# A change to a kernel

A Trainium2 kernel in Tile for eight cores. Each change is traced through the code before it is run; then its result is given, and at the end why.

## The inputs

From the reference program:

~~~python
kernel_name = 'mk_prb_d1_jaxref_r4_d62a74'
_drawn_inputs = setup_float32
def setup_float32(seed: int=0):
    np.random.seed(seed)
    _w = jnp.asarray
    def _L0_attn_setup():
        import jax, jax.numpy as jnp
        import numpy as np
        B, N, D = (4, 1024, 256)
        H, F = (16, 64)
        HD = D // H
        EPS_ATTN = 1e-08
        EPS_LN = 1e-05
        def _layernorm(x, gamma, beta):
            mu = jnp.mean(x, axis=-1, keepdims=True)
            var = jnp.var(x, axis=-1, keepdims=True)
            return (x - mu) * jax.lax.rsqrt(var + EPS_LN) * gamma + beta
        key = jax.random.key(0)
        ks = jax.random.split(key, 10)
        def kaiming(k, shape):
            fan_in = shape[1]
            return jax.random.normal(k, shape, jnp.float32) * jnp.sqrt(2.0 / fan_in)
        pm = jax.random.normal(ks[0], (H, HD, F), jnp.float32)
        return {'x': jax.random.normal(ks[1], (B, N, D), jnp.float32), 'proj': pm, 'w_qkv': kaiming(ks[2], (3 * D, D)), 'w_out': kaiming(ks[3], (D, D)), 'b_out': jnp.zeros((D,), jnp.float32), 'gamma': jnp.ones((D,), jnp.float32), 'beta': jnp.zeros((D,), jnp.float32), 'w1': kaiming(ks[4], (4 * D, D)), 'b1': jnp.zeros((4 * D,), jnp.float32), 'w2': kaiming(ks[5], (D, 4 * D)), 'b2': jnp.zeros((D,), jnp.float32)}
    _L0_attn_in = _L0_attn_setup()
    def _L0_ffn_setup():
        import jax, jax.numpy as jnp
        import numpy as np
        LN_EPS = 0.001
        EPS = 1e-05
        QB = 128.0
        def ste_round(x):
            return x + jax.lax.stop_gradient(jnp.round(x) - x)
        key = jax.random.key(0)
        k1, k2 = jax.random.split(key)
        x = jax.random.normal(k1, (4, 2048, 256), dtype=jnp.float32)
        weight = jax.random.normal(k2, (256, 256), dtype=jnp.float32) * 0.02
        ln_gamma = jnp.ones((256,), dtype=jnp.float32)
        ln_beta = jnp.zeros((256,), dtype=jnp.float32)
        return {'x': x, 'weight': weight, 'ln_gamma': ln_gamma, 'ln_beta': ln_beta}
    _L0_ffn_in = _L0_ffn_setup()
    _d = {'L0_attn_x': _L0_attn_in['x'], 'L0_attn_proj': _L0_attn_in['proj'], 'L0_attn_w_qkv': _L0_attn_in['w_qkv'], 'L0_attn_w_out': _L0_attn_in['w_out'], 'L0_attn_b_out': _L0_attn_in['b_out'], 'L0_attn_gamma': _L0_attn_in['gamma'], 'L0_attn_beta': _L0_attn_in['beta'], 'L0_attn_w1': _L0_attn_in['w1'], 'L0_attn_b1': _L0_attn_in['b1'], 'L0_attn_w2': _L0_attn_in['w2'], 'L0_attn_b2': _L0_attn_in['b2'], 'L0_ffn_weight': _L0_ffn_in['weight'], 'L0_ffn_ln_gamma': _L0_ffn_in['ln_gamma'], 'L0_ffn_ln_beta': _L0_ffn_in['ln_beta']}
    _x0 = _d['L0_attn_x']
    _d['L0_attn_x'] = jax.random.normal(jax.random.fold_in(jax.random.key(0), 1), (8, 2048, 256), dtype=_x0.dtype)
    del _x0
    return _d
def setup_float32(seed=0):
    import zlib
    import numpy as np
    out = dict(_drawn_inputs(seed))
    spreads = {'L0_attn_b_out': (0.0, 0.1),
     'L0_attn_gamma': (1.0, 0.2),
     'L0_attn_beta': (0.0, 0.1),
     'L0_attn_b1': (0.0, 0.1),
     'L0_attn_b2': (0.0, 0.1),
     'L0_ffn_ln_gamma': (1.0, 0.6),
     'L0_ffn_ln_beta': (0.0, 0.73)}
    factors = {'L0_attn_proj': 8.607}
    for name, (base, spread) in spreads.items():
        noise = np.random.default_rng([zlib.crc32(name.encode()), seed]).standard_normal(out[name].shape)
        drawn = base * np.exp(spread * noise) if base else spread * noise
        out[name] = jnp.asarray(drawn.astype(out[name].dtype))
    for name, factor in factors.items():
        out[name] = (out[name] * factor).astype(out[name].dtype)
    return out
def setup_inputs():
    return {k: jnp.asarray(v).astype(jnp.bfloat16) for k, v in setup_float32(0).items()}
~~~

## The kernel

This version passes the check below. Lines that stand in the diff are not repeated here, as marked.

~~~python
import numpy as np
import ml_dtypes
from concourse import bass, mybir
from concourse import libnrt
from concourse.kernels.custom_comms.mesh import tile_mesh_allgather_device
F32 = mybir.dt.float32
BF = mybir.dt.bfloat16
ACT = mybir.ActivationFunctionType
ALU = mybir.AluOpType
AX = mybir.AxisListType
GROUPS = [list(range(8))]
def input_shard_spec():
    return {"L0_attn_x": (("core_a", "core_b", "hbm"), None, None)}
def _consts():
    c = np.zeros((128, 128 + 128 + 34), np.float32)
    p = np.arange(128)
    c[:, 0:128] = np.eye(128)
    c[:, 128:256] = ((p[:, None] // 16) % 2) == (np.arange(128)[None] // 64)
    c[:, 256:290] = (p[:, None] // 64) == (np.arange(34)[None] // 17)
    return c.astype(ml_dtypes.bfloat16)
def gather0(tc, land, piece, store):
    routes = {}
    for a in range(128):
        arm = libnrt.ArmIdentity(a, n=128)
        src = libnrt.logical_to_physical_core_id(arm.logical, 0, trn_type="TRN2")
        dst = libnrt.logical_to_physical_core_id(arm.logical - arm.logical % 8, 0, trn_type="TRN2")
        routes[arm.logical] = (dst % 8, libnrt.get_dma_mask_from_physical(src, dst))
    with tc.collective(replica_groups=GROUPS, shared_outs=[land[:]], sems=1, alternate_barrier_sems=True) as c:
        for arm in tc.SwitchCoreId([mybir.EngineType.Pool, mybir.EngineType.SP], n=128):
            pid, mask = routes[arm.logical]
            rank = arm.logical % 8
            c.remote_dma(land[:, rank, :], piece, remote_sem=c.sems[0], pid=pid, routing_id=arm.pa.rid, dma_engine_mask=mask)
            if rank == 0:
                total = sum(bin(routes[arm.logical + r][1]).count("1") for r in range(8))
                c.wait_inc(c.sems[0], total, acquire=[land[:]])
                store()
def kernel(tc, ins, outs):
    nc = tc.nc
    V, S, T, G, SP = nc.vector, nc.scalar, nc.tensor, nc.gpsimd, nc.sync
# ... lines 40 to 58 stand in the diff
        SP.dma_start(out=xs[:, 0:4, :], in_=xv[:, 0:4, :])
        SP.dma_start(out=cc[:], in_=nc.inline_tensor(_consts(), name="kconsts")[:, :])
        ident = cc[:, 0:128]
        maskP = cc[:, 128:256]
        mask34 = cc[:, 256:290]
        wqraw = wk.tile([128, 8, 512], BF, name="hT")
        wqkv = wqraw[:].rearrange("p a b -> p (a b)")[:, 0:1536].rearrange("p (o c) -> p o c", o=6)
        S.dma_start(out=wqkv, in_=ins["L0_attn_w_qkv"].rearrange("(o p) c -> p o c", p=128))
        for g in range(1, NG):
            SP.dma_start(out=xs[:, 4 * g:4 * g + 4, :], in_=xv[:, 4 * g:4 * g + 4, :])
        pj = cst.tile([128, 2, 64], BF, name="pj")
        S.dma_start(out=pj[:], in_=ins["L0_attn_proj"].rearrange("(o h) d f -> (h d) o f", o=2))
        rows = cst.tile([16, 128], BF, name="rows")
        SP.dma_start(out=rows[0:8, :], in_=ins["L0_attn_b1"].rearrange("(o p) -> o p", p=128))
        SP.dma_start(out=rows[8:10, :], in_=ins["L0_attn_beta"].rearrange("(o p) -> o p", p=128))
        SP.dma_start(out=rows[10:12, :], in_=ins["L0_attn_gamma"].rearrange("(o p) -> o p", p=128))
        SP.dma_start(out=rows[12:14, :], in_=ins["L0_ffn_ln_gamma"].rearrange("(o p) -> o p", p=128))
        SP.dma_start(out=rows[14:16, :], in_=ins["L0_ffn_ln_beta"].rearrange("(o p) -> o p", p=128))
        wout = cst.tile([128, 2, 256], BF, name="wout")
        SP.dma_start(out=wout[:], in_=ins["L0_attn_w_out"].rearrange("(o p) c -> p o c", p=128))
        wf = cst.tile([128, 2, 256], BF, name="wf")
        SP.dma_start(out=wf[:], in_=ins["L0_ffn_weight"].rearrange("(o p) c -> p o c", p=128))
        wraw = wk.tile([128, 8, 512], BF, name="hT")
        wrawf = wraw[:].rearrange("p a b -> p (a b)")
        w1 = wrawf[:, 0:2048].rearrange("p (o c) -> p o c", o=8)
        SP.dma_start(out=w1, in_=ins["L0_attn_w1"].rearrange("(o p) c -> p o c", p=128))
        w2 = wrawf[:, 2048:4096].rearrange("p (o c) -> p o c", o=2)
        SP.dma_start(out=w2, in_=ins["L0_attn_w2"].rearrange("(o p) c -> p o c", p=128))
        gam_b = cst.tile([128, 256], BF, name="gam_b")
        SP.dma_start(out=gam_b[:], in_=ins["L0_attn_gamma"].rearrange("(o d) -> o d", o=1).broadcast_to([128, 256]))
        brow = cst.tile([1, 3, 256], BF, name="brow")
        SP.dma_start(out=brow[:, 0, :], in_=ins["L0_attn_b_out"].rearrange("(o d) -> o d", o=1))
        SP.dma_start(out=brow[:, 1, :], in_=ins["L0_attn_beta"].rearrange("(o d) -> o d", o=1))
        SP.dma_start(out=brow[:, 2, :], in_=ins["L0_attn_b2"].rearrange("(o d) -> o d", o=1))
        ones = cst.tile([128, 512], BF, name="ones")
        G.memset(ones[:], 1.0)
        onesf = cst.tile([128, 128], F32, name="onesf")
        G.memset(onesf[:], 1.0)
        nhalf = cst.tile([128, 16], F32, name="nhalf")
        G.memset(nhalf[:], -0.5)
        identf = cst.tile([128, 128], F32, name="identf")
        G.tensor_copy(identf[:], ident)
        vx = cst.tile([128, 16, 8, 34], BF, name="vx")
        vflat = vx[:].rearrange("p t c j -> p (t c j)").rearrange("p (n s) -> p n s", s=17)
        G.memset(vflat[:, :, 16:17], 1.0)
        def rstd_of(dst, src, eps, n):
# ... lines 105 to 146 stand in the diff
            V.tensor_scalar(out=wb[:, 1:2], in0=wb[:, 0:1], scalar1=1e-5, scalar2=0.5, op0=ALU.add, op1=ALU.mult)
            V.tensor_scalar(out=wb[:, 2:3], in0=wb[:, 1:2], scalar1=-1.0, scalar2=None, op0=ALU.mult)
            wneg = cst.tile([128, 2, 256], BF, name="wneg")
            V.tensor_scalar(out=wq[:], in0=wf[:], scalar1=wb[:, 1:2], scalar2=None, op0=ALU.is_gt)
# ... lines 151 to 406 stand in the diff
~~~

## The check

Each version is built for the chip and then run in the instruction-level simulator with its race detector on. The run must end, and the outputs must be finite and agree with the reference within bounds. A version can fail by a data race, a semaphore race, a deadlock, NaN or inf, wrong values, a read of memory that it has not written, or a refusal by the build. The simulator fills memory that was never written with NaN and refuses most reads of bytes that still belong to an earlier tile. Tile gives a tile its slot at its first write; tiles of one tag take their slots in the order in which the code first writes them, while other ready work may be reordered; a deadlock over slots is found when the kernel is built.

## Change 1, to the kernel above

~~~diff
--- before.py
+++ after.py
@@ -40,19 +40,22 @@
     x = ins["L0_attn_x"]
     out = outs[0]
     NG = 4
+    ET = mybir.EngineType
+    MANUAL = {ET.PE, ET.Activation, ET.DVE}
     with (
         tc.sbuf_pool(name="cst", bufs=1) as cst,
         tc.sbuf_pool(name="wk", bufs=2) as wk,
         tc.sbuf_pool(name="sm", bufs=3) as sm,
-        tc.psum_pool(name="ps", bufs=2) as ps,
-        tc.psum_pool(name="ps1", bufs=1) as ps1,
+        tc.psum_pool(name="ps", bufs=1) as ps,
     ):
-        def big():
-            return ps.tile([128, 1024], F32, name="big")
-        def mm():
-            return ps.tile([128, 512], F32, name="mm", bufs=3)
+        def rt():
+            return ps.tile([128, 512], F32, name="r", bufs=4)
+        def ht():
+            return ps.tile([128, 512], F32, name="h", bufs=2)
+        def att():
+            return ps.tile([128, 512], F32, name="at")
         def tp():
-            return ps1.tile([128, 1024], BF, name="tp")
+            return ps.tile([128, 1024], BF, name="tp")
         xs = cst.tile([128, 16, 256], BF, name="xs")
         xv = x[0].rearrange("(p t) d -> p t d", p=128)
         cc = cst.tile([128, 290], BF, name="cc")
@@ -105,42 +108,159 @@
             tmp = sm.tile([128, n], F32, name=f"rt{n}")
             V.tensor_scalar(out=tmp[:], in0=src, scalar1=eps, scalar2=None, op0=ALU.add)
             G.tensor_tensor(out=dst, in0=tmp[:], in1=nhalf[:, 0:n], op=ALU.pow)
-        unit = [0]
-        def feat(src):
-            u = unit[0]
-            unit[0] += 1
-            xb = wk.tile([128, 1024], BF, name="xb", bufs=3)
-            if u % 4 == 3:
-                V.tensor_copy(xb[:], src)
-            else:
-                S.copy(xb[:], src)
-            e = wk.tile([128, 1024], BF, name="e", bufs=3)
-            V.tensor_scalar(out=e[:], in0=xb[:], scalar1=0.0, scalar2=None, op0=ALU.min)
-            S.activation(e[:], e[:], ACT.Exp)
-            return e, xb
-        def transpose_w(dst, blocks):
-            for b0 in range(0, len(blocks), 8):
-                part = blocks[b0:b0 + 8]
-                t = tp()
-                for i, s in enumerate(part):
-                    T.transpose(t[:, i * 128:(i + 1) * 128], s, ident)
-                V.tensor_copy(dst[:, b0 * 128:(b0 + len(part)) * 128], t[:, 0:len(part) * 128])
+        def transpose_w(dst, part):
+            t = tp()
+            for i, s in enumerate(part):
+                T.transpose(t[:, i * 128:(i + 1) * 128], s, ident)
+            V.tensor_copy(dst, t[:, 0:len(part) * 128])
+        def transpose_tok(dst, src):
+            t = tp()
+            for k in range(2):
+                for j in range(4):
+                    T.transpose(t[:, k * 512 + j * 128:k * 512 + (j + 1) * 128], src[:, j, k * 128:(k + 1) * 128], ident)
+            V.tensor_copy(dst[:].rearrange("p k n -> p (k n)"), t[:])
         wqkvT = cst.tile([128, 2, 768], BF, name="wqkvT")
-        transpose_w(wqkvT[:].rearrange("p k o -> p (k o)"),
-                    [wqkv[:, o, k * 128:(k + 1) * 128] for k in range(2) for o in range(6)])
         pbd = cst.tile([128, 2, 128], BF, name="pbd")
-        for o in range(2):
-            V.tensor_tensor(out=pbd[:, o, :].rearrange("p (h f) -> p h f", h=2),
-                            in0=pj[:, o, :].unsqueeze(1).broadcast_to([128, 2, 64]),
-                            in1=maskP.rearrange("p (h f) -> p h f", h=2), op=ALU.mult)
+        cols = cst.tile([128, 16], F32, name="cols")
+        betac = cst.tile([128, 2], BF, name="betac")
+        wq = cst.tile([128, 2, 256], BF, name="wq")
+        gb = cst.tile([128, 4], F32, name="gb")
+        xn = cst.tile([128, 16, 256], BF, name="xn")
+        z = cst.tile([128, 16, 256], BF, name="z")
+        xby = cst.tile([128, 16, 256], BF, name="xby")
+        mv = cst.tile([128, 16, 2], F32, name="mv")
+        rs = cst.tile([128, 16], F32, name="rs")
+        nmr = cst.tile([128, 16], F32, name="nmr")
+        s2 = cst.tile([128, 16], F32, name="s2")
+        n2 = cst.tile([128, 16], F32, name="n2")
+        xfT = cst.tile([128, 2, 2048], BF, name="xfT")
+        amx = cst.tile([128, 4], F32, name="amx")
+        kvm = cst.tile([128, 8, 34], BF, name="kvm")
+        amine = cst.tile([128, 1], F32, name="amine")
+        aall = cst.tile([128, 8, 1], F32, name="aall")
+        bnd = cst.tile([128, 2], F32, name="bnd")
+        woutT = cst.tile([128, 2, 256], BF, name="woutT")
+        w2T = cst.tile([128, 8, 256], BF, name="w2T")
+        w1g = cst.tile([128, 2, 1024], BF, name="w1g")
+        b1c = cst.tile([128, 8], F32, name="b1c")
+        dg = cst.tile([128, 2, 128], BF, name="dg")
+        b2r = cst.tile([1, 256], BF, name="b2r")
+        xnTs, kTs, qTs, qfs = {}, {}, {}, {}
+        def w_first():
+            flat = wqkvT[:].rearrange("p k o -> p (k o)")
+            blocks = [wqkv[:, o, k * 128:(k + 1) * 128] for k in range(2) for o in range(6)]
+            transpose_w(flat[:, 0:1024], blocks[0:8])
+            transpose_w(flat[:, 1024:1536], blocks[8:12])
+            for o in range(2):
+                V.tensor_tensor(out=pbd[:, o, :].rearrange("p (h f) -> p h f", h=2),
+                                in0=pj[:, o, :].unsqueeze(1).broadcast_to([128, 2, 64]),
+                                in1=maskP.rearrange("p (h f) -> p h f", h=2), op=ALU.mult)
+        def ln_stat(g):
+            sl = slice(4 * g, 4 * g + 4)
+            st = sm.tile([128, 4, 6], F32, name="st")
+            for j in range(4):
+                V.bn_stats(st[:, j, :], xs[:, 4 * g + j, :])
+            for j in range(4):
+                V.bn_aggr(mv[:, 4 * g + j, :], st[:, j, :])
+            rstd_of(rs[:, sl], mv[:, sl, 1], 1e-5, 4)
+        def ln_apply(g):
+            sl = slice(4 * g, 4 * g + 4)
+            V.scalar_tensor_tensor(out=nmr[:, sl], in0=mv[:, sl, 0], scalar=-1.0, in1=rs[:, sl], op0=ALU.mult, op1=ALU.mult)
+            for j in range(4):
+                t = 4 * g + j
+                V.tensor_scalar(out=xn[:, t, :], in0=xs[:, t, :], scalar1=rs[:, t:t + 1], scalar2=nmr[:, t:t + 1],
+                                op0=ALU.mult, op1=ALU.add)
+        def prep_T(g):
+            xnTs[g] = wk.tile([128, 2, 512], BF, name="xnT")
+            transpose_tok(xnTs[g], xn[:, 4 * g:4 * g + 4, :])
+        def prep_kq(dst, g, base):
+            for o in range(2):
+                m = ht()
+                for k in range(2):
+                    T.matmul(m[:], wqkvT[:, k, base + o * 128:base + (o + 1) * 128], xnTs[g][:, k, :], start=(k == 0), stop=(k == 1))
+                S.copy(dst[:, o, :], m[:])
+        def prep_k(g):
+            kTs[g] = wk.tile([128, 2, 512], BF, name="kT")
+            prep_kq(kTs[g], g, 256)
+        def prep_q(g):
+            qTs[g] = wk.tile([128, 2, 512], BF, name="qT", bufs=4)
+            prep_kq(qTs[g], g, 0)
+        def prep_v(g):
+            for jj in range(2):
+                m = ht()
+                for j in range(2):
+                    for k in range(2):
+                        T.matmul(m[:, j * 256:(j + 1) * 256], xnTs[g][:, k, (2 * jj + j) * 128:(2 * jj + j + 1) * 128],
+                                 wqkvT[:, k, 512:768], start=(k == 0), stop=(k == 1))
+                t = 4 * g + 2 * jj
+                S.copy(vflat[:, t * 16:(t + 2) * 16, 0:16], m[:].rearrange("p (n s) -> p n s", s=16))
+        units = {}
+        def feat_mm(u):
+            g, jj = divmod(u, 2)
+            b = [rt() for _ in range(4)]
+            for j in range(2):
+                for o in range(2):
+                    for r in range(4):
+                        c0 = (j * 2 + o) * 128
+                        tok = (2 * jj + j) * 128
+                        T.matmul(b[r][:, c0:c0 + 128], kTs[g][32 * r:32 * r + 32, o, tok:tok + 128], pbd[32 * r:32 * r + 32, o, :],
+                                 start=True, stop=True)
+            units[u] = b
+        def feat_ew(u):
+            b = units[u]
+            parts = []
+            for i in range(2):
+                xb = wk.tile([128, 1024], BF, name="xb", bufs=3)
+                S.copy(xb[:, 0:512], b[2 * i][:])
+                (V.tensor_copy if i else S.copy)(xb[:, 512:1024], b[2 * i + 1][:])
+                e = wk.tile([128, 1024], BF, name="e", bufs=4)
+                V.tensor_scalar(out=e[:], in0=xb[:], scalar1=0.0, scalar2=None, op0=ALU.min)
+                rl = wk.tile([128, 1024], BF, name="rl", bufs=4)
+                V.tensor_scalar(out=rl[:], in0=xb[:], scalar1=0.0, scalar2=None, op0=ALU.max)
+                S.activation(e[:], e[:], ACT.Exp)
+                parts.append((e, rl))
+            units[u] = parts
+        def kv_mm(u):
+            for i in range(2):
+                for j in range(2):
+                    t = 2 * u + j
+                    for o in range(2):
+                        for r in (2 * i, 2 * i + 1):
+                            c = o * 4 + r
+                            c0 = (r % 2) * 512 + (j * 2 + o) * 128
+                            for n, part in enumerate(units[u][i]):
+                                T.matmul(kvp[:, c * 34:(c + 1) * 34], part[:, c0:c0 + 128], vx[:, t, c, :],
+                                         start=(t == 0 and c == 0 and n == 0), stop=(t == 15 and n == 1), skip_group_check=True)
+        def ffn_z(g):
+            sl = slice(4 * g, 4 * g + 4)
+            v2 = sm.tile([128, 4], F32, name="v2")
+            G.tensor_tensor(out=v2[:], in0=mv[:, sl, 1], in1=rs[:, sl], op=ALU.mult)
+            G.tensor_tensor(out=v2[:], in0=v2[:], in1=rs[:, sl], op=ALU.mult)
+            G.tensor_scalar(out=v2[:], in0=v2[:], scalar1=1e-3, scalar2=0.0, op0=ALU.add, op1=ALU.max)
+            G.tensor_tensor(out=s2[:, sl], in0=v2[:], in1=nhalf[:, 0:4], op=ALU.pow)
+            G.tensor_tensor(out=s2[:, sl], in0=s2[:, sl], in1=rs[:, sl], op=ALU.mult)
+            G.tensor_tensor(out=n2[:, sl], in0=s2[:, sl], in1=mv[:, sl, 0], op=ALU.mult)
+            G.tensor_scalar(out=n2[:, sl], in0=n2[:, sl], scalar1=-1.0, scalar2=0.0, op0=ALU.mult, op1=ALU.add)
+            for j in range(4):
+                t = 4 * g + j
+                G.tensor_scalar(out=z[:, t, :], in0=xs[:, t, :], scalar1=s2[:, t:t + 1], scalar2=n2[:, t:t + 1], op0=ALU.mult, op1=ALU.add)
+        def ffn_in(g):
+            t = tp()
+            for k in range(2):
+                for j in range(4):
+                    T.transpose(t[:, k * 512 + j * 128:k * 512 + (j + 1) * 128], z[:, 4 * g + j, k * 128:(k + 1) * 128], ident)
+            for k in range(2):
+                V.tensor_scalar(out=xfT[:, k, g * 512:(g + 1) * 512], in0=t[:, k * 512:(k + 1) * 512],
+                                scalar1=gb[:, k:k + 1], scalar2=gb[:, 2 + k:3 + k], op0=ALU.mult, op1=ALU.add)
+            V.tensor_reduce(amx[:, g:g + 1], xfT[:, :, g * 512:(g + 1) * 512], AX.XY, ALU.max, apply_absolute_value=True)
         def cols_and_ffn():
-            tc16 = tp()
-            T.transpose(tc16[:, 0:16], rows[:, :], ident[0:16, 0:16])
-            V.tensor_copy(cols[:], tc16[:, 0:16])
-            V.tensor_copy(betac[:], tc16[:, 8:10])
+            t = tp()
+            T.transpose(t[:, 0:16], rows[:, :], ident[0:16, 0:16])
+            V.tensor_copy(cols[:], t[:, 0:16])
+            V.tensor_copy(betac[:], t[:, 8:10])
             wabs = sm.tile([128, 1], F32, name="wabs")
             V.tensor_reduce(wabs[:], wf[:].rearrange("p k o -> p (k o)"), AX.X, ALU.add, apply_absolute_value=True)
-            m = mm()
+            m = ht()
             T.matmul(m[:, 0:1], onesf[:], wabs[:], start=True, stop=True)
             wb = cst.tile([128, 4], F32, name="wb")
             V.tensor_scalar(out=wb[:, 0:1], in0=m[:, 0:1], scalar1=1.0 / 65536, scalar2=None, op0=ALU.mult)
@@ -151,256 +271,294 @@
             V.tensor_scalar(out=wneg[:], in0=wf[:], scalar1=wb[:, 2:3], scalar2=None, op0=ALU.is_lt)
             V.tensor_tensor(out=wq[:], in0=wq[:], in1=wneg[:], op=ALU.subtract)
             V.tensor_scalar(out=gb[:], in0=cols[:, 12:16], scalar1=wb[:, 0:1], scalar2=None, op0=ALU.mult)
-        cols = cst.tile([128, 16], F32, name="cols")
-        betac = cst.tile([128, 2], BF, name="betac")
-        wq = cst.tile([128, 2, 256], BF, name="wq")
-        gb = cst.tile([128, 4], F32, name="gb")
-        xn = cst.tile([128, 16, 256], BF, name="xn")
-        mv = cst.tile([128, 16, 2], F32, name="mv")
-        rs = cst.tile([128, 16], F32, name="rs")
-        nmr = cst.tile([128, 16], F32, name="nmr")
-        s2 = cst.tile([128, 16], F32, name="s2")
-        n2 = cst.tile([128, 16], F32, name="n2")
-        xfT = cst.tile([128, 2, 2048], BF, name="xfT")
-        amx = cst.tile([128, 4], F32, name="amx")
-        kvp = mm()
-        qTs = []
-        def ln1(g):
-            sl = slice(4 * g, 4 * g + 4)
-            st = sm.tile([128, 4, 6], F32, name="st")
+        def w_rest():
+            transpose_w(woutT[:].rearrange("p k o -> p (k o)"),
+                        [wout[:, o, k * 128:(k + 1) * 128] for k in range(2) for o in range(2)])
+            yield
+            w1Tt = wk.tile([128, 8, 512], BF, name="hT")
+            w1T = w1Tt[:].rearrange("p a b -> p (a b)")[:, 0:2048].rearrange("p (k o) -> p k o", k=2)
+            for k in range(2):
+                transpose_w(w1T[:, k, :], [w1[:, o, k * 128:(k + 1) * 128] for o in range(8)])
+                V.tensor_scalar(out=w1g[:, k, :], in0=w1T[:, k, :], scalar1=cols[:, 10 + k:11 + k], scalar2=None, op0=ALU.mult)
+                V.tensor_scalar(out=dg[:, k, :], in0=ident, scalar1=cols[:, 10 + k:11 + k], scalar2=None, op0=ALU.mult)
+                yield
+            m = ht()
+            for c in range(8):
+                for k in range(2):
+                    T.matmul(m[:, c:c + 1], w1T[:, k, c * 128:(c + 1) * 128], betac[:, k:k + 1], start=(k == 0), stop=(k == 1))
+            V.tensor_tensor(out=b1c[:], in0=m[:, 0:8], in1=cols[:, 0:8], op=ALU.add)
+            V.tensor_tensor(out=b2r[:], in0=brow[:, 1, :], in1=brow[:, 2, :], op=ALU.add)
+            yield
+            flat = w2T[:].rearrange("p k o -> p (k o)")
+            blocks = [w2[:, o, k * 128:(k + 1) * 128] for k in range(8) for o in range(2)]
+            for i in range(2):
+                transpose_w(flat[:, i * 1024:(i + 1) * 1024], blocks[8 * i:8 * i + 8])
+                yield
+        def q_pair(g, p):
+            if p == 0:
+                qfs[g] = wk.tile([128, 8, 512], BF, name="qf", bufs=3)
+            xb = wk.tile([128, 1024], BF, name="xb", bufs=3)
+            for i in range(2):
+                c = 2 * p + i
+                o, r = divmod(c, 4)
+                m = ht()
+                T.matmul(m[:], pbd[32 * r:32 * r + 32, o, :], qTs[g][32 * r:32 * r + 32, o, :], start=True, stop=True)
+                (V.tensor_copy if i else S.copy)(xb[:, i * 512:(i + 1) * 512], m[:])
+            e = wk.tile([128, 1024], BF, name="e", bufs=4)
+            V.tensor_scalar(out=e[:], in0=xb[:], scalar1=0.0, scalar2=None, op0=ALU.min)
+            S.activation(e[:], e[:], ACT.Exp)
+            rl = wk.tile([128, 1024], BF, name="rl", bufs=4)
+            V.tensor_scalar(out=rl[:], in0=xb[:], scalar1=0.0, scalar2=None, op0=ALU.max)
+            return e, rl, qfs[g][:, 2 * p:2 * p + 2, :].rearrange("p c n -> p (c n)")
+        def q_join(e, rl, dst):
+            V.tensor_tensor(out=dst, in0=rl[:], in1=e[:], op=ALU.add)
+        ats, r1s, x1Ts, hTs, r2s, xh1s, lns = {}, {}, {}, {}, {}, {}, {}
+        def A(g, j):
+            if j == 0:
+                ats[g] = wk.tile([128, 4, 256], BF, name="att")
+            m = att()
+            for c in range(8):
+                T.matmul(m[:, c * 34:(c + 1) * 34], qfs[g][:, c, j * 128:(j + 1) * 128], kvm[:, c, :], start=True, stop=True)
+            mvw = m[:, 0:272].rearrange("p (h s) -> p h s", s=17)
+            rz = sm.tile([128, 16, 1], F32, name="rz")
+            V.tensor_scalar(out=rz[:], in0=mvw[:, :, 16:17], scalar1=1e-8, scalar2=None, op0=ALU.add)
+            V.reciprocal(rz[:], rz[:])
+            V.tensor_tensor(out=ats[g][:, j, :].rearrange("p (h d) -> p h d", h=16), in0=mvw[:, :, 0:16],
+                            in1=rz[:].broadcast_to([128, 16, 16]), op=ALU.mult)
+        def T1(g):
+            at = ats[g]
+            ats[g] = wk.tile([128, 2, 512], BF, name="atT")
+            transpose_tok(ats[g], at)
+        def stat(key, r, jj):
+            if jj == 0:
+                lns[key] = (sm.tile([128, 4, 6], F32, name="st"), sm.tile([128, 4, 2], F32, name="mvx"))
+            st, mvx = lns[key]
+            for j in range(2 * jj, 2 * jj + 2):
+                V.bn_stats(st[:, j, :], r[j])
+            if jj:
+                for j in range(4):
+                    V.bn_aggr(mvx[:, j, :], st[:, j, :])
+                rsx = sm.tile([128, 4], F32, name="rsx")
+                rstd_of(rsx[:], mvx[:, :, 1], 1e-5, 4)
+                lns[key] = (mvx, rsx)
+        def stat_end(key):
+            mvx, rsx = lns[key]
+            nb = sm.tile([128, 4], F32, name="nb")
+            V.scalar_tensor_tensor(out=nb[:], in0=mvx[:, :, 0], scalar=-1.0, in1=rsx[:], op0=ALU.mult, op1=ALU.mult)
+            lns[key] = (rsx, nb)
+        def R1(g, jj):
+            if jj == 0:
+                r1s[g] = []
+            m = rt()
+            for j in range(2):
+                t = 4 * g + 2 * jj + j
+                tok = (2 * jj + j) * 128
+                o = m[:, j * 256:(j + 1) * 256]
+                T.matmul(o, ident, xn[:, t, :], start=True, stop=False)
+                T.matmul(o, ones[0:1, 0:128], brow[:, 0, :], start=False, stop=False)
+                for k in range(2):
+                    T.matmul(o, ats[g][:, k, tok:tok + 128], woutT[:, k, :], start=False, stop=(k == 1))
+                r1s[g].append(o)
+            stat((1, g), r1s[g], jj)
+        def X(g):
+            stat_end((1, g))
+            rs1, nb1 = lns[(1, g)]
+            xh1s[g] = wk.tile([128, 4, 256], BF, name="xh1")
             for j in range(4):
-                V.bn_stats(st[:, j, :], xs[:, 4 * g + j, :])
-                V.bn_aggr(mv[:, 4 * g + j, :], st[:, j, :])
-            rstd_of(rs[:, sl], mv[:, sl, 1], 1e-5, 4)
-            V.scalar_tensor_tensor(out=nmr[:, sl], in0=mv[:, sl, 0], scalar=-1.0, in1=rs[:, sl], op0=ALU.mult, op1=ALU.mult)
-            for j in range(4):
-                t = 4 * g + j
-                V.tensor_scalar(out=xn[:, t, :], in0=xs[:, t, :], scalar1=rs[:, t:t + 1], scalar2=nmr[:, t:t + 1],
-                                  op0=ALU.mult, op1=ALU.add)
-        def xfer_T(dst, src):
-            tpt = tp()
+                S.activation(xh1s[g][:, j, :], r1s[g][j], ACT.Identity, bias=nb1[:, j:j + 1], scale=rs1[:, j:j + 1])
+        def T2(g):
+            x1Ts[g] = wk.tile([128, 2, 512], BF, name="x1T")
+            transpose_tok(x1Ts[g], xh1s[g])
+        def H(g, c):
+            if c == 0:
+                hTs[g] = wk.tile([128, 8, 512], BF, name="hT")
+            m = ht()
             for k in range(2):
-                for j in range(4):
-                    T.transpose(tpt[:, k * 512 + j * 128:k * 512 + (j + 1) * 128], src[:, j, k * 128:(k + 1) * 128], ident)
-            V.tensor_copy(dst, tpt[:])
-        def kfeat(g):
-            xnT = wk.tile([128, 2, 512], BF, name="xnT")
-            xfer_T(xnT[:].rearrange("p k n -> p (k n)"), xn[:, 4 * g:4 * g + 4, :])
-            kT = wk.tile([128, 2, 512], BF, name="kT")
-            qT = wk.tile([128, 2, 512], BF, name="qT", bufs=4)
-            qTs.append(qT)
-            for dst, base in ((kT, 256), (qT, 0)):
-                for o in range(2):
-                    m = mm()
-                    for k in range(2):
-                        T.matmul(m[:], wqkvT[:, k, base + o * 128:base + (o + 1) * 128], xnT[:, k, :], start=(k == 0), stop=(k == 1))
-                    S.copy(dst[:, o, :], m[:])
-                if base == 256:
-                    for jj in range(2):
-                        m = mm()
-                        for j in range(2):
-                            for k in range(2):
-                                T.matmul(m[:, j * 256:(j + 1) * 256], xnT[:, k, (2 * jj + j) * 128:(2 * jj + j + 1) * 128],
-                                         wqkvT[:, k, 512:768], start=(k == 0), stop=(k == 1))
-                        t = 4 * g + 2 * jj
-                        S.copy(vflat[:, t * 16:(t + 2) * 16, 0:16], m[:].rearrange("p (n s) -> p n s", s=16))
-            for jj in range(2):
-                b = [big(), big()]
-                for j in range(2):
-                    for o in range(2):
-                        for r in range(4):
-                            c0 = (r % 2) * 512 + (j * 2 + o) * 128
-                            tok = (2 * jj + j) * 128
-                            T.matmul(b[r // 2][:, c0:c0 + 128], kT[32 * r:32 * r + 32, o, tok:tok + 128], pbd[32 * r:32 * r + 32, o, :],
-                                     start=True, stop=True)
-                for i in range(2):
-                    e, xb = feat(b[i][:])
-                    rl = wk.tile([128, 1024], BF, name="rl", bufs=2)
-                    V.tensor_scalar(out=rl[:], in0=xb[:], scalar1=0.0, scalar2=None, op0=ALU.max)
-                    for j in range(2):
-                        t = 4 * g + 2 * jj + j
-                        for o in range(2):
-                            for r in (2 * i, 2 * i + 1):
-                                c = o * 4 + r
-                                c0 = (r % 2) * 512 + (j * 2 + o) * 128
-                                for n, part in enumerate((e, rl)):
-                                    T.matmul(kvp[:, c * 34:(c + 1) * 34], part[:, c0:c0 + 128], vx[:, t, c, :],
-                                             start=(t == 0 and c == 0 and n == 0), stop=(t == 15 and n == 1), skip_group_check=True)
-        def ffn_z(g):
-            sl = slice(4 * g, 4 * g + 4)
-            v2 = sm.tile([128, 4], F32, name="v2")
-            G.tensor_tensor(out=v2[:], in0=mv[:, sl, 1], in1=rs[:, sl], op=ALU.mult)
-            G.tensor_tensor(out=v2[:], in0=v2[:], in1=rs[:, sl], op=ALU.mult)
-            rstd_of(s2[:, sl], v2[:], 1e-3, 4)
-            G.tensor_tensor(out=s2[:, sl], in0=s2[:, sl], in1=rs[:, sl], op=ALU.mult)
-            G.tensor_tensor(out=n2[:, sl], in0=s2[:, sl], in1=mv[:, sl, 0], op=ALU.mult)
-            G.tensor_scalar(out=n2[:, sl], in0=n2[:, sl], scalar1=-1.0, scalar2=0.0, op0=ALU.mult, op1=ALU.add)
-            for j in range(4):
-                t = 4 * g + j
-                G.tensor_scalar(out=z[:, t, :], in0=xs[:, t, :], scalar1=s2[:, t:t + 1], scalar2=n2[:, t:t + 1], op0=ALU.mult, op1=ALU.add)
-        def ffn_in(g):
-            tpt = tp()
-            for k in range(2):
-                for j in range(4):
-                    T.transpose(tpt[:, k * 512 + j * 128:k * 512 + (j + 1) * 128], z[:, 4 * g + j, k * 128:(k + 1) * 128], ident)
-            for k in range(2):
-                V.tensor_scalar(out=xfT[:, k, g * 512:(g + 1) * 512], in0=tpt[:, k * 512:(k + 1) * 512],
-                                scalar1=gb[:, k:k + 1], scalar2=gb[:, 2 + k:3 + k], op0=ALU.mult, op1=ALU.add)
-            V.tensor_reduce(amx[:, g:g + 1], xfT[:, :, g * 512:(g + 1) * 512], AX.XY, ALU.max, apply_absolute_value=True)
-        z = cst.tile([128, 16, 256], BF, name="z")
-        ln1(0)
-        for g in range(NG):
-            if g + 1 < NG:
-                ln1(g + 1)
-            kfeat(g)
-        for g in range(NG):
-            ffn_z(g)
-        kvm = cst.tile([128, 8, 34], BF, name="kvm")
-        V.tensor_tensor(out=kvm[:], in0=kvp[:, 0:272].rearrange("p (c j) -> p c j", j=34),
-                        in1=mask34.unsqueeze(1).broadcast_to([128, 8, 34]), op=ALU.mult)
-        qfs = []
-        for g in range(NG):
-            qf = wk.tile([128, 8, 512], BF, name="qf", bufs=4)
-            qfs.append(qf)
-            for o in range(2):
-                b = [big(), big()]
-                for r in range(4):
-                    bk = b[r // 2][:, (r % 2) * 512:(r % 2 + 1) * 512]
-                    T.matmul(bk, pbd[32 * r:32 * r + 32, o, :], qTs[g][32 * r:32 * r + 32, o, :], start=True, stop=True)
-                for i in range(2):
-                    c = o * 4 + 2 * i
-                    dst = qf[:, c:c + 2, :].rearrange("p c n -> p (c n)")
-                    e, xb = feat(b[i][:])
-                    V.tensor_scalar(out=dst, in0=xb[:], scalar1=0.0, scalar2=None, op0=ALU.max)
-                    V.tensor_tensor(out=dst, in0=dst, in1=e[:], op=ALU.add)
-        cols_and_ffn()
-        for g in range(NG):
-            ffn_in(g)
-        amine = cst.tile([128, 1], F32, name="amine")
-        V.tensor_reduce(amine[:], amx[:], AX.X, ALU.max)
-        aall = cst.tile([128, 8, 1], F32, name="aall")
-        tile_mesh_allgather_device(tc, aall[:], amine[:], "R p f -> S p R f", replica_groups=GROUPS)
-        woutT = cst.tile([128, 2, 256], BF, name="woutT")
-        transpose_w(woutT[:].rearrange("p k o -> p (k o)"),
-                    [wout[:, o, k * 128:(k + 1) * 128] for k in range(2) for o in range(2)])
-        w1Tt = wk.tile([128, 8, 512], BF, name="hT")
-        w1T = w1Tt[:].rearrange("p a b -> p (a b)")[:, 0:2048].rearrange("p (k o) -> p k o", k=2)
-        transpose_w(w1T.rearrange("p k o -> p (k o)"),
-                    [w1[:, o, k * 128:(k + 1) * 128] for k in range(2) for o in range(8)])
-        w2T = cst.tile([128, 8, 256], BF, name="w2T")
-        transpose_w(w2T[:].rearrange("p k o -> p (k o)"),
-                    [w2[:, o, k * 128:(k + 1) * 128] for k in range(8) for o in range(2)])
-        m = mm()
-        for c in range(8):
-            for k in range(2):
-                T.matmul(m[:, c:c + 1], w1T[:, k, c * 128:(c + 1) * 128], betac[:, k:k + 1], start=(k == 0), stop=(k == 1))
-        b1c = cst.tile([128, 8], F32, name="b1c")
-        V.tensor_tensor(out=b1c[:], in0=m[:, 0:8], in1=cols[:, 0:8], op=ALU.add)
-        w1g = cst.tile([128, 2, 1024], BF, name="w1g")
-        dg = cst.tile([128, 2, 128], BF, name="dg")
-        for k in range(2):
-            V.tensor_scalar(out=w1g[:, k, :], in0=w1T[:, k, :], scalar1=cols[:, 10 + k:11 + k], scalar2=None, op0=ALU.mult)
-            V.tensor_scalar(out=dg[:, k, :], in0=ident, scalar1=cols[:, 10 + k:11 + k], scalar2=None, op0=ALU.mult)
-        b2r = cst.tile([1, 256], BF, name="b2r")
-        V.tensor_tensor(out=b2r[:], in0=brow[:, 1, :], in1=brow[:, 2, :], op=ALU.add)
-        am2 = sm.tile([128, 1], F32, name="am2")
-        V.tensor_reduce(am2[:], aall[:].rearrange("p r o -> p (r o)"), AX.X, ALU.max)
-        m = mm()
-        T.transpose(m[0:1, 0:128], am2[:], identf[:])
-        am1 = sm.tile([1, 1], F32, name="am1")
-        V.tensor_reduce(am1[:], m[0:1, 0:128], AX.X, ALU.max)
-        m = mm()
-        T.matmul(m[:, 0:1], onesf[0:1, :], am1[:], start=True, stop=True)
-        bnd = cst.tile([128, 2], F32, name="bnd")
-        V.tensor_scalar(out=bnd[:, 0:1], in0=m[:, 0:1], scalar1=(128.0 - 1e-5) / 128.0, scalar2=None, op0=ALU.mult)
-        V.tensor_scalar(out=bnd[:, 1:2], in0=m[:, 0:1], scalar1=-(128.0 - 1e-5) / 128.0, scalar2=None, op0=ALU.mult)
-        for g in range(NG):
-            V.tensor_scalar(out=xfT[:, :, g * 512:(g + 1) * 512], in0=xfT[:, :, g * 512:(g + 1) * 512],
-                            scalar1=bnd[:, 0:1], scalar2=bnd[:, 1:2], op0=ALU.min, op1=ALU.max)
-        def ln_stats(r_list, tag):
-            st = sm.tile([128, 4, 6], F32, name="st")
-            mvx = sm.tile([128, 4, 2], F32, name="mvx" + tag)
-            for j in range(4):
-                V.bn_stats(st[:, j, :], r_list[j])
-                V.bn_aggr(mvx[:, j, :], st[:, j, :])
-            rsx = sm.tile([128, 4], F32, name="rsx" + tag)
-            rstd_of(rsx[:], mvx[:, :, 1], 1e-5, 4)
-            nb = sm.tile([128, 4], F32, name="nb" + tag)
-            V.scalar_tensor_tensor(out=nb[:], in0=mvx[:, :, 0], scalar=-1.0, in1=rsx[:], op0=ALU.mult, op1=ALU.mult)
-            return rsx, nb
-        ov = out.rearrange("r (p t) d -> p r t d", p=128)
-        for g in range(NG):
-            atT = wk.tile([128, 2, 512], BF, name="atT")
-            at = wk.tile([128, 4, 256], BF, name="at")
-            for j in range(4):
-                m = mm()
+                T.matmul(m[:], w1g[:, k, c * 128:(c + 1) * 128], x1Ts[g][:, k, :], start=(k == 0), stop=(k == 1))
+            S.activation(hTs[g][:, c, :], m[:], ACT.Gelu, bias=b1c[:, c:c + 1])
+        def R2(g, jj):
+            if jj == 0:
+                r2s[g] = []
+            m = rt()
+            for j in range(2):
+                tok = (2 * jj + j) * 128
+                o = m[:, j * 256:(j + 1) * 256]
+                T.matmul(o, ones[0:1, 0:128], b2r[:], start=True, stop=False)
+                for k in range(2):
+                    T.matmul(o[:, k * 128:(k + 1) * 128], x1Ts[g][:, k, tok:tok + 128], dg[:, k, :], start=False, stop=False, skip_group_check=True)
                 for c in range(8):
-                    T.matmul(m[:, c * 34:(c + 1) * 34], qfs[g][:, c, j * 128:(j + 1) * 128], kvm[:, c, :], start=True, stop=True)
-                mvw = m[:, 0:272].rearrange("p (h s) -> p h s", s=17)
-                rz = sm.tile([128, 16, 1], F32, name="rz")
-                V.tensor_scalar(out=rz[:], in0=mvw[:, :, 16:17], scalar1=1e-8, scalar2=None, op0=ALU.add)
-                V.reciprocal(rz[:], rz[:])
-                V.tensor_tensor(out=at[:, j, :].rearrange("p (h d) -> p h d", h=16), in0=mvw[:, :, 0:16],
-                                in1=rz[:].broadcast_to([128, 16, 16]), op=ALU.mult)
-            xfer_T(atT[:].rearrange("p k n -> p (k n)"), at[:])
-            r1 = []
-            for jj in range(2):
-                m = mm()
-                for j in range(2):
-                    t = 4 * g + 2 * jj + j
-                    tok = (2 * jj + j) * 128
-                    o = m[:, j * 256:(j + 1) * 256]
-                    T.matmul(o, ident, xn[:, t, :], start=True, stop=False)
-                    T.matmul(o, ones[0:1, 0:128], brow[:, 0, :], start=False, stop=False)
-                    for k in range(2):
-                        T.matmul(o, atT[:, k, tok:tok + 128], woutT[:, k, :], start=False, stop=(k == 1))
-                    r1.append(o)
-            rs1, nb1 = ln_stats(r1, "1")
-            xh1 = wk.tile([128, 4, 256], BF, name="xh1")
-            for j in range(4):
-                S.activation(xh1[:, j, :], r1[j], ACT.Identity, bias=nb1[:, j:j + 1], scale=rs1[:, j:j + 1])
-            x1T = wk.tile([128, 2, 512], BF, name="x1T")
-            xfer_T(x1T[:].rearrange("p k n -> p (k n)"), xh1[:])
-            hT = wk.tile([128, 8, 512], BF, name="hT")
-            for c2 in range(4):
-                b = big()
-                for i in range(2):
-                    c = 2 * c2 + i
-                    for k in range(2):
-                        T.matmul(b[:, i * 512:(i + 1) * 512], w1g[:, k, c * 128:(c + 1) * 128], x1T[:, k, :], start=(k == 0), stop=(k == 1))
-                for i in range(2):
-                    c = 2 * c2 + i
-                    S.activation(hT[:, c, :], b[:, i * 512:(i + 1) * 512], ACT.Gelu, bias=b1c[:, c:c + 1])
-            r2 = []
-            for jj in range(2):
-                m = mm()
-                for j in range(2):
-                    tok = (2 * jj + j) * 128
-                    o = m[:, j * 256:(j + 1) * 256]
-                    T.matmul(o, ones[0:1, 0:128], b2r[:], start=True, stop=False)
-                    for k in range(2):
-                        T.matmul(o[:, k * 128:(k + 1) * 128], x1T[:, k, tok:tok + 128], dg[:, k, :], start=False, stop=False, skip_group_check=True)
-                    for c in range(8):
-                        T.matmul(o, hT[:, c, tok:tok + 128], w2T[:, c, :], start=False, stop=(c == 7))
-                    r2.append(o)
-            rs2, nb2 = ln_stats(r2, "2")
+                    T.matmul(o, hTs[g][:, c, tok:tok + 128], w2T[:, c, :], start=False, stop=(c == 7))
+                r2s[g].append(o)
+        def B(g, jj):
+            m = ht()
+            for j in range(2):
+                t = 4 * g + 2 * jj + j
+                o = m[:, j * 256:(j + 1) * 256]
+                T.matmul(o, ident, xs[:, t, :], start=True, stop=False)
+                T.matmul(o, ones[0:1, 0:128], brow[:, 1, :], start=False, stop=False)
+                for k in range(2):
+                    T.matmul(o, xfT[:, k, t * 128:(t + 1) * 128], wq[:, k, :], start=False, stop=(k == 1))
+            t = 4 * g + 2 * jj
+            V.tensor_copy(xby[:, t:t + 2, :].rearrange("p j d -> p (j d)"), m[:])
+        def U(g):
+            stat_end((2, g))
+            rs2, nb2 = lns[(2, g)]
             u = wk.tile([128, 4, 256], BF, name="u")
             for j in range(4):
-                S.activation(u[:, j, :], r2[j], ACT.Identity, bias=nb2[:, j:j + 1], scale=rs2[:, j:j + 1])
-            xby = wk.tile([128, 4, 256], BF, name="xby")
-            for jj in range(2):
-                m = mm()
-                for j in range(2):
-                    t = 4 * g + 2 * jj + j
-                    o = m[:, j * 256:(j + 1) * 256]
-                    T.matmul(o, ident, xs[:, t, :], start=True, stop=False)
-                    T.matmul(o, ones[0:1, 0:128], brow[:, 1, :], start=False, stop=False)
-                    for k in range(2):
-                        T.matmul(o, xfT[:, k, t * 128:(t + 1) * 128], wq[:, k, :], start=False, stop=(k == 1))
-                S.copy(xby[:, 2 * jj:2 * jj + 2, :].rearrange("p j d -> p (j d)"), m[:])
+                S.activation(u[:, j, :], r2s[g][j], ACT.Identity, bias=nb2[:, j:j + 1], scale=rs2[:, j:j + 1])
+            return u
+        ov = out.rearrange("r (p t) d -> p r t d", p=128)
+        def F(g, u):
             V.tensor_tensor(out=u[:], in0=u[:], in1=gam_b[:].unsqueeze(1).broadcast_to([128, 4, 256]), op=ALU.mult)
             stg = wk.tile([128, 1024], BF, name="stg")
-            V.tensor_tensor(out=stg[:], in0=u[:].rearrange("p j d -> p (j d)"), in1=xby[:].rearrange("p j d -> p (j d)"), op=ALU.add)
+            V.tensor_tensor(out=stg[:], in0=u[:].rearrange("p j d -> p (j d)"),
+                            in1=xby[:, 4 * g:4 * g + 4, :].rearrange("p j d -> p (j d)"), op=ALU.add)
+            return stg
+        def send(g, stg):
             ev = wk.tile([128, 8, 1024], BF, name="ev", bufs=2)
             gather0(tc, ev, stg[:], lambda: SP.dma_start(
                 out=ov[:, :, 4 * g:4 * g + 4, :].rearrange("p r t d -> p r (t d)"), in_=ev[:]))
+        def gmax_mine():
+            V.tensor_reduce(amine[:], amx[:], AX.X, ALU.max)
+        def gmax_bound():
+            am2 = sm.tile([128, 1], F32, name="am2")
+            V.tensor_reduce(am2[:], aall[:].rearrange("p r o -> p (r o)"), AX.X, ALU.max)
+            m = ht()
+            T.transpose(m[0:1, 0:128], am2[:], identf[:])
+            am1 = sm.tile([1, 1], F32, name="am1")
+            V.tensor_reduce(am1[:], m[0:1, 0:128], AX.X, ALU.max)
+            m = ht()
+            T.matmul(m[:, 0:1], onesf[0:1, :], am1[:], start=True, stop=True)
+            V.tensor_scalar(out=bnd[:, 0:1], in0=m[:, 0:1], scalar1=(128.0 - 1e-5) / 128.0, scalar2=None, op0=ALU.mult)
+            V.tensor_scalar(out=bnd[:, 1:2], in0=m[:, 0:1], scalar1=-(128.0 - 1e-5) / 128.0, scalar2=None, op0=ALU.mult)
+        def clamp(g):
+            V.tensor_scalar(out=xfT[:, :, g * 512:(g + 1) * 512], in0=xfT[:, :, g * 512:(g + 1) * 512],
+                            scalar1=bnd[:, 0:1], scalar2=bnd[:, 1:2], op0=ALU.min, op1=ALU.max)
+        kvp = att()
+        with tc.manual_schedule(engines=MANUAL):
+            ln_stat(0)
+            w_first()
+            ln_apply(0)
+            prep_T(0)
+            ln_stat(1)
+            prep_k(0)
+            ln_apply(1)
+            for u in range(8):
+                g, jj = divmod(u, 2)
+                feat_mm(u)
+                if u == 0:
+                    prep_v(0)
+                    prep_q(0)
+                if jj == 0 and g + 1 < NG:
+                    prep_T(g + 1)
+                    prep_k(g + 1)
+                if jj == 1 and g + 1 < NG:
+                    prep_v(g + 1)
+                    prep_q(g + 1)
+                feat_ew(u)
+                if jj == 0:
+                    ffn_z(g)
+                    if g + 2 < NG:
+                        ln_stat(g + 2)
+                else:
+                    if g + 2 < NG:
+                        ln_apply(g + 2)
+                if u == 1:
+                    cols_and_ffn()
+                if u >= 2 and jj == 0:
+                    ffn_in(g - 1)
+                if u:
+                    kv_mm(u - 1)
+            first = q_pair(0, 0)
+            kv_mm(7)
+            V.tensor_tensor(out=kvm[:], in0=kvp[:, 0:272].rearrange("p (c j) -> p c j", j=34),
+                            in1=mask34.unsqueeze(1).broadcast_to([128, 8, 34]), op=ALU.mult)
+            ffn_in(3)
+            gmax_mine()
+        tile_mesh_allgather_device(tc, aall[:], amine[:], "R p f -> S p R f", replica_groups=GROUPS)
+        with tc.manual_schedule(engines=MANUAL):
+            wr = w_rest()
+            prev = first
+            for p in range(1, 4):
+                cur = q_pair(0, p)
+                q_join(*prev)
+                next(wr, None)
+                prev = cur
+            cur = q_pair(1, 0)
+            q_join(*prev)
+            prev = cur
+            for p in range(1, 4):
+                A(0, p - 1)
+                cur = q_pair(1, p)
+                q_join(*prev)
+                next(wr, None)
+                prev = cur
+            A(0, 3)
+            q_join(*prev)
+            T1(0)
+            R1(0, 0)
+            R1(0, 1)
+            for _ in wr:
+                pass
+            gmax_bound()
+            X(0)
+            clamp(0)
+            T2(0)
+            clamp(1)
+        for g in range(NG):
+            with tc.manual_schedule(engines=MANUAL):
+                n = g + 1
+                more = n < NG
+                if more:
+                    A(n, 0)
+                H(g, 0)
+                if more:
+                    A(n, 1)
+                H(g, 1)
+                if more:
+                    A(n, 2)
+                H(g, 2)
+                if g:
+                    u = U(g - 1)
+                if more:
+                    A(n, 3)
+                H(g, 3)
+                if g:
+                    stg = F(g - 1, u)
+                else:
+                    clamp(2)
+                    clamp(3)
+            if g:
+                send(g - 1, stg)
+            with tc.manual_schedule(engines=MANUAL):
+                if more:
+                    T1(n)
+                H(g, 4)
+                if more:
+                    R1(n, 0)
+                H(g, 5)
+                if more:
+                    R1(n, 1)
+                H(g, 6)
+                B(g, 0)
+                H(g, 7)
+                R2(g, 0)
+                stat((2, g), r2s[g], 0)
+                if more:
+                    X(n)
+                q = []
+                if g < 2:
+                    q = [q_pair(g + 2, 0), q_pair(g + 2, 1)]
+                if more:
+                    T2(n)
+                R2(g, 1)
+                stat((2, g), r2s[g], 1)
+                B(g, 1)
+                if q:
+                    q_join(*q[0])
+                    q_join(*q[1])
+                    for p in (2, 3):
+                        q_join(*q_pair(g + 2, p))
+                if not more:
+                    stg = F(g, U(g))
+        send(NG - 1, stg)
~~~

### Trace

1. The hunks in order.
 - Pools: PSUM tags `big`, `mm`, `tp` become `r` (4), `h` (2), `at` (1), `tp` (1).
 - Setup: `feat` is removed, the `cst` tiles are hoisted, and `xby` becomes a `cst` tile [128,16,256]. `e` and `rl` get 4 buffers, `qf` 3. `ffn_z` moves its add to Pool.
 - Stages become functions: `prep_*`, `feat_mm/ew`, `kv_mm`, `q_pair`, `A`, `R1`, `X`, `H`, `R2`, `B`, `U`, `F`.
 - They are issued inside `tc.manual_schedule(engines=MANUAL)` for PE, ACT and DVE. The collectives stay outside those blocks.

2. PSUM space. Every tile is 2 KiB per partition: 512 F32 or 1024 BF. The total is 4+2+1+1 = 8 banks of 8. It fits exactly.

3. SBUF space, in bytes per partition with each tile rounded to 32.
 - `cst` from `xs` through `vx`: 24224. `wqkvT` to `gb` bring it to 28960; `xn`, `z`, `xby` to 53536; the statistics and `xfT` to 62112; `amx` to `bnd` to 62784; `woutT`, `w2T`, `w1g`, `b1c`, `dg`, `b2r`, `wb`, `wneg` to 74112.
 - `wk`: `hT` 16384, `xb` 6144, `e` 8192, `rl` 8192, `xnT` 4096, `kT` 4096, `qT` 8192, `qf` 24576, six two-buffer 2 KiB tags 24576, `ev` 32768. Sum 137216.
 - `sm`: `st` 288, `rz` 192, eight small tags at 96 = 768. Sum 1248.
 - Total 212576. The Trainium skill gives about 208 KiB usable after the descriptor scratch, about 212,800, leaving only about 200 bytes. The old version sums to 65920+143360+1536 = 210816. The new sum fits, narrowly; whether the allgather helper takes SBUF is not printed.

4. With three engines fixed in code order, does any tile get its first write before the last access of the tile whose slot it needs? First `r`. `feat_mm(u)` takes four and `feat_ew(u)` reads all four before `feat_mm(u+1)`. Later `r1s[0]` takes two, freed by `X(0)`. In trip g=0, `R1(1,*)` takes the other two and `R2(0,*)` the freed two. `X(1)` frees a pair; in trip 1 `U(0)` comes before `R2(1,0)`, and `R1(2,*)` uses what `X(1)` freed. At most four are live. In trip 3 there is no `R1`, so it is easier.

5. `at`: `kvp` holds the only slot from `kv_mm(0)` until the `kvm` multiply. `A(0,0)` comes in the next block, after that multiply. Each `A` finishes its DVE reads before the next. `h` and `tp` tiles are consumed at once within each function, and the generator's `m` is consumed before its `yield`.

6. `e`/`rl`, four slots: `feat_ew(u)` adds two while unit u-1 holds two, and `kv_mm(u-2)` was issued in trip u-1. `q_pair(0,0)` precedes `kv_mm(7)`, but `kv_mm(6)` has freed unit 6. Later at most two pairs are open.

7. `hT`, two slots: `wqraw`, `wraw`, `w1Tt`, `hTs[0..3]`. `w1Tt` needs `wqraw` finished, which `w_first` does. `hTs[0]` needs one of `w1Tt` and `wraw` finished: the generator has six yields, six `next` calls happen, and `for _ in wr` drains it before `H(0,0)`. `hTs[1]` can take the other of the two slots; `w1Tt` is last read by the `b1c` matmuls. `hTs[2]` follows `R2(0,1)`. No cycle.

8. `qf`, three slots for four tiles: `qfs[3]` is first written in trip g=1, and `qfs[0]` was last read by `A(0,3)`. `qfs[2]`, written in trip 0, is read by `A(2,*)` in trip 1. `x1T`: `T2(n)` writes while `x1Ts[g]` is still due in `R2(g,1)`; two slots cover it.

9. Pool is not in `MANUAL`; can it close a cycle? It reads `rt4` (3 slots) and writes `rs`, `rsx`, `s2`, and alone uses `v2`. Its operands come from earlier DVE work, and `X`, `U`, `ln_apply` read results of earlier Pool operations. `send` needs `stg` from `F`, already issued. Nothing points forward.

10. Row tiles in one bank. The Trainium skill warns that TensorE writes from different row tiles into one bank collide. `feat_mm` writes rows `32 * r` only to `b[r]`, one bank per r. `q_pair` gives each head its own `h` tile, and reuse of that bank waits for the copy, which follows the matmul. No two row tiles share a live bank.

11. Accumulation in `kvp`: `start=(t == 0 and c == 0 and n == 0)`. The first matmul in `kv_mm(0)` is i=0, j=0, o=0, r=0, n=0, hence c=0, t=0, so the one clearing matmul is the first issued. As the Trainium skill has it, that clears bits for the whole bank and the other columns overwrite on first touch. The last trip has t=14,15 with stop at 15. Two groups per `h` or `r` bank in `prep_v`, `R1`, `R2`, `B` run one after the other, so the second clear cannot spoil an open group.

12. Layout. In `feat_ew` the `xb` tile of pass i holds `b[2i]` then `b[2i+1]`; `kv_mm` reads `(r % 2) * 512 + (j * 2 + o) * 128`. These agree. `q_pair` sends c=2p+i to `qf[:, 2p:2p+2]`, and `A` pairs it with `kvm[:, c, :]`.

13. Is anything read before being written?
 - `prep_T(1)` at u=0 follows `ln_apply(1)`; `prep_T(2)` at u=2 follows `ln_apply(2)` at u=1; `prep_T(3)` at u=4 follows u=3.
 - `kv_mm(2)` needs `vx` for group 1, written at u=1.
 - `ffn_in(0)` at u=2 follows `cols_and_ffn` at u=1 and `ffn_z(0)` at u=0.
 - `F(g)` reads `xby` after `B(g,1)`; `clamp(2)` and `clamp(3)` run in trip 0, before `B(2,0)`.
 - `U(g-1)` follows `stat((2, g-1), ..., 1)`; `r1s` has four entries by `X`.
 All are covered.

14. New operands. `ffn_z` runs `G.tensor_scalar` with add and max on SBUF tiles, then the same `pow` with `nhalf`. The max with 0 leaves a positive variance unchanged. No Pool operand lies in PSUM, and no name shadows an engine handle.

15. Weighing: no step reached a failure. The riskiest items are the narrow SBUF margin, which the sum in step 3 keeps inside the limit, and the early `kvp` slot, closed by the `kvm` multiply before `A(0,0)`. The forecast is a pass, with a refusal for space as the first alternative and a slot deadlock as the second.

Verdict before the run: it passes the check (chance of passing: 75 in 100).

### Result

The version passed the check.

## Why change 1 passed

A near version deadlocked:

~~~text
concourse.bass_interp.DeadlockException: Deadlock detected!
Tile e_400 (needed by I-401, InstTensorScalarPtr from kernel.py::217) is waiting for a slot of tag 'e' (without tag= or offset=, a tile's tag is its name) of pool 'wk' (bufs=3); all of that tag's slots are held by e_311, e_319, e_392.
If the tiles on a line above must be live at the same time, raise bufs= for their tag or give some of them another tag.
Core 0, ins I-403, InstTensorScalarPtr from kernel.py::219 deadlocked waiting for instruction I-401, InstTensorScalarPtr from kernel.py::217 to start in instruction I-403
[cut]
~~~

From that version to this one:

~~~diff
--- before.py
+++ after.py
@@ -214,7 +214,7 @@
                 S.copy(xb[:, 0:512], b[2 * i][:])
                 (V.tensor_copy if i else S.copy)(xb[:, 512:1024], b[2 * i + 1][:])
-                e = wk.tile([128, 1024], BF, name="e", bufs=3)
+                e = wk.tile([128, 1024], BF, name="e", bufs=4)
                 V.tensor_scalar(out=e[:], in0=xb[:], scalar1=0.0, scalar2=None, op0=ALU.min)
-                rl = wk.tile([128, 1024], BF, name="rl", bufs=3)
+                rl = wk.tile([128, 1024], BF, name="rl", bufs=4)
                 V.tensor_scalar(out=rl[:], in0=xb[:], scalar1=0.0, scalar2=None, op0=ALU.max)
                 S.activation(e[:], e[:], ACT.Exp)
@@ -305,8 +305,8 @@
                 T.matmul(m[:], pbd[32 * r:32 * r + 32, o, :], qTs[g][32 * r:32 * r + 32, o, :], start=True, stop=True)
                 (V.tensor_copy if i else S.copy)(xb[:, i * 512:(i + 1) * 512], m[:])
-            e = wk.tile([128, 1024], BF, name="e", bufs=3)
+            e = wk.tile([128, 1024], BF, name="e", bufs=4)
             V.tensor_scalar(out=e[:], in0=xb[:], scalar1=0.0, scalar2=None, op0=ALU.min)
             S.activation(e[:], e[:], ACT.Exp)
-            rl = wk.tile([128, 1024], BF, name="rl", bufs=3)
+            rl = wk.tile([128, 1024], BF, name="rl", bufs=4)
             V.tensor_scalar(out=rl[:], in0=xb[:], scalar1=0.0, scalar2=None, op0=ALU.max)
             return e, rl, qfs[g][:, 2 * p:2 * p + 2, :].rearrange("p c n -> p (c n)")
~~~

The tightest place is the slot count of `e` and `rl` under a fixed issue order. The main loop issues `feat_ew(u)` before `kv_mm(u - 1)`. Each `feat_ew` takes two `e` tiles, and the two of unit u-1 are still unread by `kv_mm(u - 1)`, so in issue order four are live at once. The line that keeps it right is `e = wk.tile([128, 1024], BF, name="e", bufs=4)`, with its twin for `rl`.

The near version had `bufs=3` there. Its message shows an `e` tile waiting while three others hold every slot. The blocked instruction is a `tensor_scalar` on DVE, and a later one is stuck behind it. The second tile of `feat_ew(u)` would need a slot that only `kv_mm(u - 1)` frees. At u = 1, the first trip that needs a fourth slot, `cols_and_ffn()` stands before `kv_mm(0)`: its `T.matmul(m[:, 0:1], onesf[:], wabs[:], start=True, stop=True)` comes earlier in the fixed PE order, and `wabs` comes from a DVE reduction behind the blocked write, so neither engine can go on. The PE links of this chain are read from the code; the message names only the slot and the DVE instructions.

The rule comes from the message: tiles of one tag live at the same time need that many `bufs`. With four, the tail also fits: `first = q_pair(0, 0)` adds one to unit 7's two, after `kv_mm(6)` is issued. In the second block at most two pairs are open before `q_join`.

On a chip. No chip run of this version is shown, and a pass in the simulator leaves that open.

The trace in hindsight. The forecast was right, and step 6 decided it: four slots against two tiles of unit u plus two of unit u-1, the count that the near version's three slots missed. The sums of step 3 recount as given; its eight small `sm` tags are `rt4`, `v2`, `wabs`, `mvx`, `rsx`, `nb`, `am2` and `am1`. Step 10 misnames one thing: a `c` of `q_pair` is a block of 32 rows, which is two heads of 16, not one head; each block still has its own `h` tile, so the conclusion stands. The pass settles the narrow space margin and the helper's unseen SBUF use left open in step 3.

To carry over. When a change fixes the issue order of several engines and delays a consumer by one stage, count for each tag the tiles live at once before the delayed reader is issued, and compare that with `bufs`.
